# A change to a kernel

A Trainium2 kernel in raw Bass. Each change is traced through the code before it is run; then its result is given, and at the end why.

## The inputs

From the reference program:

~~~python
kernel_name = 'mk_macaron_d1_jaxref_r8_24705e'
_drawn_inputs = setup_inputs
def setup_inputs(seed: int=0):
    np.random.seed(seed)
    _w = jnp.asarray
    def _L0_attn_setup():
        import jax, jax.numpy as jnp
        import numpy as np
        D_MODEL = 128
        D_INNER = 256
        D_STATE = 16
        DT_RANK = 64
        D_CONV = 4
        EPS = 1e-05
        B_SZ, L = (2, 256)
        def _silu(x):
            return x * jax.nn.sigmoid(x)
        key = jax.random.key(seed)
        ks = jax.random.split(key, 8)
        s = 0.02
        inp = {'x': jax.random.normal(ks[0], (B_SZ, L, D_MODEL), jnp.float32), 'in_proj_w': jax.random.normal(ks[1], (D_MODEL, 2 * D_INNER), jnp.float32) * s, 'conv_w': jax.random.normal(ks[2], (D_INNER, 1, D_CONV), jnp.float32) * s, 'conv_b': jnp.zeros((D_INNER,), jnp.float32), 'x_proj_w': jax.random.normal(ks[3], (D_INNER, DT_RANK + 2 * D_STATE), jnp.float32) * s, 'dt_proj_w': jax.random.normal(ks[4], (DT_RANK, D_INNER), jnp.float32) * s, 'dt_proj_b': jax.random.normal(ks[5], (D_INNER,), jnp.float32) * s, 'A_log': jnp.log(jnp.broadcast_to(jnp.arange(1, D_STATE + 1, dtype=jnp.float32), (D_INNER, D_STATE))), 'D': jnp.ones((D_INNER,), jnp.float32), 'out_proj_w': jax.random.normal(ks[6], (D_INNER, D_MODEL), jnp.float32) * s, 'norm_w': jnp.ones((D_MODEL,), jnp.float32)}
        return inp
    _L0_attn_in = _L0_attn_setup()
    def _L0_ffn_setup():
        import jax, jax.numpy as jnp
        import numpy as np
        TOP_K = 2
        key = jax.random.key(seed)
        k0, k1, k2, k3 = jax.random.split(key, 4)
        B, T, C, E, F = (4, 256, 128, 8, 512)
        x = jax.random.normal(k0, (B, T, C), dtype=jnp.float32)
        gate_w = jax.random.normal(k1, (C, E), dtype=jnp.float32) * 0.02
        w1 = jax.random.normal(k2, (E, C, F), dtype=jnp.float32) * 0.02
        w2 = jax.random.normal(k3, (E, F, C), dtype=jnp.float32) * 0.02
        return {'x': x, 'gate_w': gate_w, 'w1': w1, 'w2': w2}
    _L0_ffn_in = _L0_ffn_setup()
    _d = {'L0_attn_x': _L0_attn_in['x'], 'L0_attn_in_proj_w': _L0_attn_in['in_proj_w'], 'L0_attn_conv_w': _L0_attn_in['conv_w'], 'L0_attn_conv_b': _L0_attn_in['conv_b'], 'L0_attn_x_proj_w': _L0_attn_in['x_proj_w'], 'L0_attn_dt_proj_w': _L0_attn_in['dt_proj_w'], 'L0_attn_dt_proj_b': _L0_attn_in['dt_proj_b'], 'L0_attn_A_log': _L0_attn_in['A_log'], 'L0_attn_D': _L0_attn_in['D'], 'L0_attn_out_proj_w': _L0_attn_in['out_proj_w'], 'L0_attn_norm_w': _L0_attn_in['norm_w'], 'L0_ffn_gate_w': _L0_ffn_in['gate_w'], 'L0_ffn_w1': _L0_ffn_in['w1'], 'L0_ffn_w2': _L0_ffn_in['w2']}
    _x0 = _d['L0_attn_x']
    _d['L0_attn_x'] = jax.random.normal(jax.random.fold_in(jax.random.key(seed), 1), (16, 256, 128), dtype=_x0.dtype)
    del _x0
    return _d
def setup_inputs(seed=0):
    import zlib
    import numpy as np
    out = dict(_drawn_inputs(seed))
    spreads = {'L0_attn_conv_b': (0.0, 0.8), 'L0_attn_D': (1.0, 0.6), 'L0_attn_norm_w': (1.0, 0.6)}
    factors = {'L0_attn_in_proj_w': 8.0,
     'L0_attn_conv_w': 8.0,
     'L0_attn_x_proj_w': 8.0,
     'L0_attn_dt_proj_w': 8.0,
     'L0_attn_dt_proj_b': 8.0,
     'L0_attn_A_log': 8.0,
     'L0_attn_out_proj_w': 8.0}
    for name, (base, spread) in spreads.items():
        noise = np.random.default_rng([zlib.crc32(name.encode()), seed]).standard_normal(out[name].shape)
        drawn = base * np.exp(spread * noise) if base else spread * noise
        out[name] = jnp.asarray(drawn.astype(out[name].dtype))
    for name, factor in factors.items():
        out[name] = (out[name] * factor).astype(out[name].dtype)
    return out
~~~

## The kernel

This version passes the check below. Parts that the changes do not touch are left out, as marked.

~~~python
import concourse.bass as bass
from concourse import mybir
from contextlib import ExitStack
F32 = mybir.dt.float32
F32R = mybir.dt.float32r
BF16 = mybir.dt.bfloat16
I32 = mybir.dt.int32
U32 = mybir.dt.uint32
ALU = mybir.AluOpType
ACT = mybir.ActivationFunctionType
P = 128
BATCH, SEQ, C = 16, 256, 128
E, F = 8, 512
DI, NST, RANK, TAPS = 256, 16, 64, 4
W_CHUNK = 2
EPS = 1e-5
RSQRT_GUESS = float(0x5F3759DF)
TILES = BATCH * SEQ // P
PAIR_TILES = 4
PAIRS = TILES // PAIR_TILES
SEQ_TILES = SEQ // P
TOK = PAIR_TILES * P
KF = F // P
HALVES = DI // P
XP = RANK + 2 * NST
BC = 2 * NST
UNITS = NST // 2
UNIT = 2 * HALVES * SEQ
FIRST_FULL, END_FULL, LAST = 2, PAIRS - 1, PAIRS + 1
SEQ_START = (1, 15)
TRANSPOSE, CONV, GATE, XPROJ, DTPROJ = range(5)
UNIT0 = 6
SCAN_LAG, SUM_LAG = 1, 3
YFIN = UNIT0 + UNITS + SUM_LAG
OUTP = YFIN + 1
SEQ_END = OUTP + 1
FRONT_PLACES = (TRANSPOSE, CONV, GATE, XPROJ, DTPROJ, *range(UNIT0, UNIT0 + UNITS), OUTP)
class Stages:
    def __init__(self, j, ffn1, ssm, ffn2, next_route):
        self.j, self.ffn1, self.ssm, self.ffn2 = j, ffn1, ssm, ffn2
        order = sorted([(e, 0, e) for e in range(E) if ffn1] + [(e + 1.5, 1, e) for e in range(E) if ffn2])
        self.steps = [(s, e) for _, s, e in order]
        lead = 0 if ffn1 else 2
        self.l1 = {2 * (i + lead): i for i in range(len(self.steps))}
        self.l2 = {slot + 3: i for slot, i in self.l1.items()}
        self.combine = {slot + 4: i for slot, i in self.l1.items()}
        self.routes = [(0, 2, 1, -2)] if ffn2 else []
        self.seq_norm = None
        if ffn1:
            last = [slot for slot, i in self.l1.items() if self.steps[i][0] == 0][-1]
            self.seq_norm = last + 5
            if next_route:
                self.routes.append((last + 2, last + 3, 0, 1))
        ends = [max(self.combine) + 1] + ([SEQ_START[1] + SEQ_END + 1] if ssm else [])
        self.slots = max(ends + [r[1] + 3 for r in self.routes] + [self.seq_norm + 1 if ffn1 else 0])
        full = not isinstance(j, int)
        self.ffn_before = 16 * j - 16 if full or j > 0 and j < LAST and j != 1 else {0: 0, 1: 8, LAST: 16 * PAIRS - 8}[j]
        self.routes_before = 2 * j - 1 if full or 0 < j < PAIRS and j != 1 else {0: 1, 1: 2, PAIRS: 14, LAST: 15}[j]
        self.seqs_before = 2 * j - 2 if full or j else 0
        self.front_before = 2 * self.routes_before + len(FRONT_PLACES) * self.seqs_before
        order = []
        for slot in range(self.slots):
            for r, (_, at, _, _) in enumerate(self.routes):
                if slot == at:
                    order.append(("rows", r))
                if slot == at + 1:
                    order.append(("logits", r))
            order += [(at, q) for q, at in self.seq_tasks(slot) if at in FRONT_PLACES]
        self.front_at = {use: n for n, use in enumerate(order)}
    def seq_tasks(self, slot):
        if not self.ssm:
            return []
        return [(q, slot - SEQ_START[q]) for q in range(2) if 0 <= slot - SEQ_START[q] <= SEQ_END]
    def front(self, *use):
        return self.front_before + self.front_at[use]
    def pair(self, stage):
        return self.j - (2 if stage else 0)
def some(count):
    return not isinstance(count, int) or count > 0
def macaron_mamba_moe(nc, x, in_proj_w, conv_w, conv_b, x_proj_w, dt_proj_w, dt_proj_b, A_log, D,
                      out_proj_w, norm_w, gate_w, w1, w2, out):
    ctx = ExitStack()
    with ctx:
        def sb(name, shape, dt=F32):
            return ctx.enter_context(nc.sbuf_tensor(name, shape, dt))
        def ps(name, shape):
            return ctx.enter_context(nc.psum_tensor(name, shape, F32))
        def sem(name):
            return ctx.enter_context(nc.semaphore(name))
# ... lines 90 to 103 left out
        d_sb = sb("d_sb", [P, HALVES])
        alog_sb = sb("alog_sb", [P, HALVES, NST])
        a_sb = sb("a_sb", [P, HALVES, NST])
        xproj_sb = sb("xproj_sb", [P, HALVES, XP])
        xbc_sb = sb("xbc_sb", [P, HALVES, 3, BC])
        dtproj_sb = sb("dtproj_sb", [RANK, DI])
        outproj_sb = sb("outproj_sb", [P, HALVES, C])
        ident = sb("ident", [P, P])
        pick = sb("pick", [3 * BC, BC, P], BF16)
        expert_ids = sb("expert_ids", [P, E])
# ... lines 114 to 128 left out
        logits = sb("logits", [P, PAIR_TILES, E])
# ... lines 130 to 153 left out
        NDA = 4
        dA = sb("dA", [P, NDA, 2, HALVES, SEQ])
        w1_sb = dA[:, :, :, :, :].rearrange("p u n h t -> p (u n h t)").rearrange("p (e f) -> p e f", e=E)
        NDBU = 3
        dBu = sb("dBu", [P, NDBU, 2, HALVES, SEQ])
        state = sb("state", [P, 2, 2, HALVES, SEQ])
        cs = sb("cs", [P, 2, 2, SEQ])
        prod = sb("prod", [P, 2, 2, HALVES, SEQ])
        yskip = sb("yskip", [P, HALVES, SEQ])
        yT = sb("yT", [P, HALVES, SEQ])
        hP = ps("hP", [P, 2, 2, TOK])
        oP = ps("oP", [P, PAIR_TILES, C])
        front = ps("front", [P, TOK])
        bP = ps("bP", [P, 2, SEQ])
        yP = ps("yP", [P, HALVES, SEQ])
        x0_in = sem("x0_in")
        x_in = sem("x_in")
# ... lines 171 to 173 left out
        w1_split = sem("w1_split")
        small_in = sem("small_in")
        ident_ready = sem("ident_ready")
        ident_zero = sem("ident_zero")
        a_exp_ready = sem("a_exp_ready")
        a_ready = sem("a_ready")
        ssm_weights_ready = sem("ssm_weights_ready")
        route_rows_ready = sem("route_rows_ready")
        seq_rows_ready = sem("seq_rows_ready")
        lnT_ready = sem("lnT_ready")
        front_full = sem("front_full")
        front_read = sem("front_read")
# ... lines 186 to 194 left out
        dA_ready = sem("dA_ready")
        bc3_ready = sem("bc3_ready")
        b_full = sem("b_full")
        b_read = sem("b_read")
        scan_done = sem("scan_done")
        prod_ready = sem("prod_ready")
        prod_done = sem("prod_done")
        sum_done = sem("sum_done")
        y_ready = sem("y_ready")
        out_done = sem("out_done")
        block = ctx.enter_context(nc.Block())
        SMALL_DMAS = 11
        def iterations(eng, body):
            body(Stages(0, True, False, False, True))
            body(Stages(1, True, True, False, True))
            with eng.Fori(FIRST_FULL, END_FULL) as j:
                body(Stages(j, True, True, True, True))
            body(Stages(PAIRS - 1, True, True, True, False))
            body(Stages(PAIRS, False, True, True, False))
            body(Stages(LAST, False, False, True, False))
        @block.sync
        def _(sp):
            sp.dma_start(x_all[:, 0:PAIR_TILES, :], x_rows[:, 0:PAIR_TILES, :]).then_inc(x0_in, 16)
            sp.dma_start(gate_sb[:, :], gate_w).then_inc(gate_in, 16)
            for c in range(E // W_CHUNK):
                es = slice(c * W_CHUNK, (c + 1) * W_CHUNK)
                sp.dma_start(w1_sb[:, es, :], w1[es].rearrange("e c f -> c e f")).then_inc(w1_in[c], 16)
                sp.dma_start(w2_sb[:, es, :, :], w2[es].rearrange("e (k p) c -> p e k c", p=P)).then_inc(w2_in[c], 16)
            sp.dma_start(x_all[:, PAIR_TILES:, :], x_rows[:, PAIR_TILES:, :]).then_inc(x_in, 16)
            def body(st):
                if st.ffn2:
                    sp.wait_ge(combined, st.ffn_before + len(st.steps))
                    t = st.pair(1) * PAIR_TILES
                    sp.dma_start(out_rows[:, bass.ds(t, PAIR_TILES), :],
                                 x_all[:, bass.ds(t, PAIR_TILES), :]).then_inc(out_done, 16)
            iterations(sp, body)
            sp.wait_ge(out_done, 16 * PAIRS)
        @block.gpsimd
        def _(pool):
            pool.memset(ident[:, :], 0.0).then_inc(ident_zero, 1)
            pool.wait_ge(ident_zero, 1)
            pool.affine_select(out=ident[:, :], in_=ident[:, :], compare_op=ALU.not_equal, fill=1.0,
                               base=0, pattern=[[-1, P]], channel_multiplier=1).then_inc(ident_ready, 1)
            pool.iota(expert_ids[:, :], [[1, E]], base=0, channel_multiplier=0,
                      allow_small_or_imprecise_dtypes=True).then_inc(ident_ready, 1)
            def body(st):
                for slot in range(st.slots):
                    for q, at in st.seq_tasks(slot):
                        if UNIT0 <= at - SCAN_LAG < UNIT0 + UNITS:
                            k = at - SCAN_LAG - UNIT0
                            u = (st.seqs_before + q) * UNITS + k
                            pool.wait_ge(scan_done, u + 1)
                            pool.wait_ge(front_read, st.front(UNIT0 + k, q) + 1)
                            if some(u - 1):
                                pool.wait_ge(sum_done, u - 1)
                            pool.tensor_tensor(prod[:, k % 2], state[:, k % 2],
                                               cs[:, k % 2].unsqueeze(2).broadcast_to([P, 2, HALVES, SEQ]),
                                               ALU.mult).then_inc(prod_ready, 1)
                            pool.wait_ge(prod_ready, u + 1)
                            pool.tensor_tensor(prod[:, k % 2, 0], prod[:, k % 2, 0], prod[:, k % 2, 1],
                                               ALU.add).then_inc(prod_done, 1)
            iterations(pool, body)
        @block.scalar
        def _(act):
            act.dma_start(inproj_sb[:, :], in_proj_w).then_inc(small_in, 16)
            act.dma_start(taps_sb[:, :, :], conv_w.rearrange("d o k -> (o d) k").partition_broadcast(P)).then_inc(small_in, 16)
            act.dma_start(normw_sb[:, :], norm_w.rearrange("(p o) -> p o", o=1)).then_inc(small_in, 16)
            with nc.allow_non_contiguous_dma(reason="vectors of 256 over partitions"):
                act.dma_start(convb_sb[:, :], conv_b.rearrange("(h p) -> p h", p=P)).then_inc(small_in, 16)
                act.dma_start(dtb_sb[:, :], dt_proj_b.rearrange("(h p) -> p h", p=P)).then_inc(small_in, 16)
                act.dma_start(d_sb[:, :], D.rearrange("(h p) -> p h", p=P)).then_inc(small_in, 16)
            act.dma_start(alog_sb[:, :, :], A_log.rearrange("(h p) n -> p h n", p=P)).then_inc(small_in, 16)
            act.dma_start(xproj_sb[:, :, :], x_proj_w.rearrange("(h p) n -> p h n", p=P)).then_inc(small_in, 16)
            act.dma_start(dtproj_sb[:, :], dt_proj_w).then_inc(small_in, 16)
            act.dma_start(outproj_sb[:, :, :], out_proj_w.rearrange("(h p) n -> p h n", p=P)).then_inc(small_in, 16)
            act.dma_start(xbc_sb[:, :, 0, :], x_proj_w[:, RANK:XP].rearrange("(h p) n -> p h n", p=P)).then_inc(small_in, 16)
            act.wait_ge(small_in, 16 * SMALL_DMAS)
            act.preload_act_table_set("natural_log_exp_and_others")
            act.activation(a_sb[:, :, :], alog_sb[:, :, :], ACT.Exp).then_inc(a_exp_ready, 1)
            def router_exp(r):
                act.preload_act_table_set("natural_log_exp_and_others")
                act.wait_ge(gap_ready, r + 1)
                act.activation(top_exp[:, :], top_gap[:, :], ACT.Exp).then_inc(gap_exp_ready, 1)
            def body(st):
                if isinstance(st.j, int) and st.j == 1:
                    act.wait_ge(a_ready, 1)
                for slot in range(st.slots):
                    if slot in st.l1:
                        i = st.l1[slot]
                        f = st.ffn_before + i
                        act.preload_act_table_set("gelu_and_others")
                        if some(f - 1):
                            act.wait_ge(o_full, f - 1)
                        for g in range(2):
                            act.wait_ge(h_full, 2 * f + g + 1)
                            act.activation(hT[:, i % 2, 2 * g:2 * g + 2, :], hP[:, g], ACT.Gelu).then_inc(gelu_done, 1)
                    for r, (_, at, _, _) in enumerate(st.routes):
                        if slot == at + 2:
                            router_exp(st.routes_before + r)
                    for q, at in st.seq_tasks(slot):
                        m = st.seqs_before + q
                        if at == CONV:
                            act.preload_act_table_set("silu_and_others")
                            act.wait_ge(front_full, st.front(at, q) + 1)
                            if some(m - 1):
                                act.wait_ge(y_ready, m - 1)
                            for h in range(HALVES):
                                ins = act.activation(xi[:, q, h, :], front[:, h * SEQ:(h + 1) * SEQ], ACT.Silu,
                                                     bias=convb_sb[:, h:h + 1])
                            ins.then_inc(front_read, 1)
                        if at == GATE:
                            act.preload_act_table_set("silu_and_others")
                            act.wait_ge(front_full, st.front(at, q) + 1)
                            act.activation(sres[:, q, :, :], front[:, :].rearrange("p (h t) -> p h t", h=HALVES),
                                           ACT.Silu).then_inc(front_read, 1)
                        if at == DTPROJ + 1:
                            act.preload_act_table_set("natural_log_exp_and_others")
                            act.wait_ge(sp_arg, 2 * m + 1)
                            act.activation(ez[:, :, :], zneg[:, :, :], ACT.Exp).then_inc(sp_act, 1)
                            act.wait_ge(sp_arg, 2 * m + 2)
                            act.activation(lnz[:, :, :], ez1[:, :, :], ACT.Ln).then_inc(sp_act, 1)
                        if UNIT0 <= at < UNIT0 + UNITS:
                            k = at - UNIT0
                            if k % 2 == 0:
                                act.preload_act_table_set("natural_log_exp_and_others")
                                if k == 0:
                                    act.wait_ge(delta_ready, m + 1)
                                for kk in (k, k + 1):
                                    u = m * UNITS + kk
                                    if some(u - NDA + 1):
                                        act.wait_ge(scan_done, u - NDA + 1)
                                    for n in range(2):
                                        for h in range(HALVES):
                                            ins = act.activation(dA[:, kk % NDA, n, h, 1:SEQ], delta[:, h, 1:SEQ], ACT.Exp,
                                                                 scale=a_sb[:, h, 2 * kk + n:2 * kk + n + 1])
                                    ins.then_inc(dA_ready, 1)
                            u = m * UNITS + k
                            act.wait_ge(front_full, st.front(at, q) + 1)
                            if some(u - 1):
                                act.wait_ge(prod_done, u - 1)
                            act.activation(cs[:, k % 2], front[:, :].rearrange("p (n t) -> p n t", n=2),
                                           ACT.Copy).then_inc(front_read, 1)
            router_exp(0)
            iterations(act, body)
        @block.vector
        def _(dve):
            def rsqrt(dst, src, eps):
                n = slice(0, src.shape[1])
                dve.tensor_scalar(rs_in[:, n], src, eps, None, ALU.add)
                dve.drain()
                dve.tensor_scalar(rs_int[:, n], rs_in[:, n].bitcast(I32), 1, None, ALU.logical_shift_right)
                dve.tensor_scalar(rs_half[:, n], rs_in[:, n], -0.5, None, ALU.mult)
                dve.drain()
                dve.tensor_scalar(dst.bitcast(I32), rs_int[:, n], -1.0, RSQRT_GUESS, ALU.mult, ALU.add)
                dve.drain()
                for _ in range(3):
# ... lines 351 to 353 left out
                    dve.drain()
                    dve.scalar_tensor_tensor(dst, rs_t[:, n], 1.5, dst, ALU.add, ALU.mult)
                    dve.drain()
            def mean_and_var(t0, n):
                dve.drain()
                for i in range(n):
                    dve.bn_stats(stats[:, i, :], x_all[:, bass.ds(t0 + i, 1), :].squeeze(1))
                dve.drain()
                for i in range(n):
                    dve.bn_aggr(moments[:, i, :], stats[:, i, :])
                dve.drain()
            def normalise(t0):
                mean_and_var(t0, PAIR_TILES)
                rsqrt(rstd[:, :], moments[:, :, 1], EPS)
                for i in range(PAIR_TILES):
                    ins = dve.tensor_scalar(route_rows[:, i, :], x_all[:, bass.ds(t0 + i, 1), :].squeeze(1),
                                            moments[:, i, 0:1], rstd[:, i:i + 1], ALU.subtract, ALU.mult)
                ins.then_inc(route_rows_ready, 1)
            def normalise_seqs(t0):
                xs = x_all[:, bass.ds(t0, PAIR_TILES), :]
                mean_and_var(t0, PAIR_TILES)
                rsqrt(rstd[:, :], moments[:, :, 1], EPS)
                dve.tensor_tensor(rms_in[:, :], rstd[:, :], rstd[:, :], ALU.mult)
                for i in range(PAIR_TILES):
                    dve.tensor_scalar(lrow[:, i, :], x_all[:, bass.ds(t0 + i, 1), :].squeeze(1),
                                      moments[:, i, 0:1], rstd[:, i:i + 1], ALU.subtract, ALU.mult)
                dve.drain()
                dve.tensor_tensor(rms_in[:, :], rms_in[:, :], moments[:, :, 1], ALU.mult)
                dve.tensor_tensor(xs, xs, lrow[:, :, :], ALU.add)
                dve.drain()
                rsqrt(rstd2[:, :], rms_in[:, :], EPS)
                for i in range(PAIR_TILES):
                    ins = dve.tensor_scalar(seq_rows[:, i, :], lrow[:, i, :], rstd2[:, i:i + 1], None, ALU.mult)
                ins.then_inc(seq_rows_ready, 1)
            def take_rows(s, use):
                dve.wait_ge(front_full, use + 1)
                dve.tensor_copy(lnT_hi[s][:, :], front[:, :])
                dve.tensor_copy(lnT[:, :], front[:, :]).then_inc(front_read, 1)
                dve.drain()
                dve.tensor_tensor(lnT_lo[s][:, :], lnT[:, :], lnT_hi[s][:, :].bitcast(F32), ALU.subtract).then_inc(lnT_ready, 1)
            def route(s, r, use):
                dve.wait_ge(front_full, use + 1)
                dve.tensor_copy(logits[:, :, :].rearrange("p t e -> p (t e)"),
                                front[:, 0:PAIR_TILES * E]).then_inc(front_read, 1)
                dve.drain()
                for i in range(PAIR_TILES):
                    dve.max(top[:, i, :], logits[:, i, :])
                dve.drain()
                dve.tensor_tensor(top_gap[:, :], top[:, :, 1], top[:, :, 0], ALU.subtract).then_inc(gap_ready, 1)
                for i in range(PAIR_TILES):
                    dve.max_index(top_at[:, i, :], top[:, i, :], logits[:, i, :])
                dve.drain()
                dve.tensor_copy(top_atf[:, :, :], top_at[:, :, 0:2])
                dve.wait_ge(gap_exp_ready, r + 1)
                dve.tensor_scalar(top_sum[:, :], top_exp[:, :], 1.0, None, ALU.add)
                dve.drain()
                dve.reciprocal(top_sum[:, :], top_sum[:, :])
                dve.drain()
                dve.tensor_scalar(top_w[:, :, 0], top_sum[:, :], 0.5, None, ALU.mult)
                dve.scalar_tensor_tensor(top_w[:, :, 1], top_exp[:, :], 0.5, top_sum[:, :], ALU.mult, ALU.mult)
                full = [P, PAIR_TILES, E]
                for k in range(2):
                    dve.tensor_tensor(onehot[:, k], expert_ids[:, :].unsqueeze(1).broadcast_to(full),
                                      top_atf[:, :, k:k + 1].broadcast_to(full), ALU.is_equal)
                dve.drain()
                for k in range(2):
                    dve.tensor_tensor(onehot[:, k], onehot[:, k], top_w[:, :, k:k + 1].broadcast_to(full), ALU.mult)
                dve.drain()
                dve.tensor_tensor(combine_w[s][:, :, :], onehot[:, 0], onehot[:, 1], ALU.add)
                dve.drain()
            def split_w1(c):
                es = slice(c * W_CHUNK, (c + 1) * W_CHUNK)
                dve.wait_ge(w1_in[c], 16)
                dve.tensor_copy(w1_hi[:, es, :], w1_sb[:, es, :])
                dve.drain()
                dve.tensor_tensor(w1_lo[:, es, :], w1_sb[:, es, :], w1_hi[:, es, :].bitcast(F32),
                                  ALU.subtract).then_inc(w1_split, 1)
# ... lines 431 to 434 left out
            dve.wait_ge(ident_ready, 2)
            route(0, 0, 1)
            for c in range(1, E // W_CHUNK):
                split_w1(c)
            dve.drain()
            def ssm_weights():
                dve.wait_ge(small_in, 16 * SMALL_DMAS)
                dve.tensor_scalar(inproj_sb[:, :], inproj_sb[:, :], normw_sb[:, 0:1], None, ALU.mult)
                dve.memset(xnT[:, 0:TAPS - 1], 0.0)
                dve.memset(dA[:, :, :, :, 0:1], 0.0)
                dve.drain()
                for k in range(TAPS):
                    dve.tensor_tensor(convw_sb[:, k, :], inproj_sb[:, 0:DI], taps_sb[:, :, k], ALU.mult)
                dve.tensor_copy(resw_sb[:, :], inproj_sb[:, DI:])
                for part in (1, 2):
                    dve.tensor_copy(xbc_sb[:, :, part, :], xbc_sb[:, :, 0, :])
                dve.wait_ge(ident_ready, 2)
                for part in range(3):
                    r = slice(part * BC, (part + 1) * BC)
                    dve.tensor_copy(pick[r], ident[r, r].unsqueeze(2).broadcast_to([BC, BC, P]))
                dve.drain()
                dve.wait_ge(a_exp_ready, 1)
                dve.tensor_scalar(a_sb[:, :, :], a_sb[:, :, :], -1.0, None, ALU.mult).then_inc(a_ready, 1)
            def body(st):
                if isinstance(st.j, int) and st.j == 0:
                    dve.wait_ge(x_in, 16)
                for slot in range(st.slots):
                    if slot in st.combine:
                        i = st.combine[slot]
                        s, e = st.steps[i]
                        t0 = st.pair(s) * PAIR_TILES
# ... lines 466 to 468 left out
                        for t in range(PAIR_TILES):
                            xt = x_all[:, bass.ds(t0 + t, 1), :].squeeze(1)
                            ins = dve.scalar_tensor_tensor(xt, oP[:, t, :], combine_w[s][:, t, e:e + 1], xt,
                                                           ALU.mult, ALU.add)
                        ins.then_inc(combined, 1)
                    for r, (norm, at, s, ahead) in enumerate(st.routes):
                        if slot == norm:
                            normalise((st.j + ahead) * PAIR_TILES)
                        if slot == at + 1:
                            take_rows(s, st.front("rows", r))
                        if slot == at + 2:
                            route(s, st.routes_before + r, st.front("logits", r))
                    if slot == st.seq_norm:
                        normalise_seqs(st.j * PAIR_TILES)
                    for q, at in st.seq_tasks(slot):
                        m = st.seqs_before + q
                        t0 = (st.j - 1) * PAIR_TILES + q * SEQ_TILES
                        xs = x_all[:, bass.ds(t0, SEQ_TILES), :]
# ... lines 487 to 504 left out
                        if at == DTPROJ + 1:
                            dve.wait_ge(front_full, st.front(DTPROJ, q) + 1)
                            for h in range(HALVES):
                                ins = dve.tensor_scalar(z[:, h, :], front[:, h * SEQ:(h + 1) * SEQ],
                                                        dtb_sb[:, h:h + 1], None, ALU.add)
                            ins.then_inc(front_read, 1)
                            dve.drain()
                            dve.scalar_tensor_tensor(zneg[:, :, :], z[:, :, :], -1.0, z[:, :, :], ALU.mult,
                                                     ALU.min).then_inc(sp_arg, 1)
                            dve.wait_ge(sp_act, 2 * m + 1)
                            dve.tensor_scalar(ez1[:, :, :], ez[:, :, :], 1.0, None, ALU.add).then_inc(sp_arg, 1)
                            dve.drain()
                            dve.scalar_tensor_tensor(ez[:, :, :], ez1[:, :, :], -1.0, ez[:, :, :], ALU.add, ALU.subtract)
                            dve.drain()
                            dve.wait_ge(sp_act, 2 * m + 2)
                            dve.tensor_tensor(lnz[:, :, :], lnz[:, :, :], ez[:, :, :], ALU.subtract)
                            dve.drain()
                            if some(m):
                                dve.wait_ge(dA_ready, m * UNITS)
                            dve.scalar_tensor_tensor(delta[:, :, :], z[:, :, :], 0.0, lnz[:, :, :], ALU.max,
                                                     ALU.add).then_inc(delta_ready, 1)
                            dve.drain()
                            dve.tensor_tensor(udx[:, :, :], delta[:, :, :], xi[:, q, :, :], ALU.mult)
                            dve.drain()
                        if UNIT0 <= at < UNIT0 + UNITS:
                            k = at - UNIT0
                            shape = [P, 2, HALVES, SEQ]
                            u = m * UNITS + k
                            dve.wait_ge(b_full, u + 1)
                            if some(u - NDBU + 1):
# ... lines 535 to 537 left out
                        if UNIT0 <= at - SCAN_LAG < UNIT0 + UNITS:
                            k = at - SCAN_LAG - UNIT0
                            u = m * UNITS + k
                            dve.wait_ge(b_read, u + 1)
                            dve.wait_ge(dA_ready, u + 1)
                            if some(u - 1):
                                dve.wait_ge(prod_done, u - 1)
                            dve.tensor_tensor_scan(state[:, k % 2].rearrange("p n h t -> p (n h t)"),
                                                   dA[:, k % NDA].rearrange("p n h t -> p (n h t)"),
                                                   dBu[:, k % NDBU].rearrange("p n h t -> p (n h t)"),
                                                   0.0, ALU.mult, ALU.add).then_inc(scan_done, 1)
                        if at == YFIN:
                            dve.wait_ge(sum_done, (m + 1) * UNITS)
                            for h in range(HALVES):
                                dve.scalar_tensor_tensor(yskip[:, h, :], xi[:, q, h, :], d_sb[:, h:h + 1], yP[:, h, :],
                                                         ALU.mult, ALU.add)
                            dve.drain()
                            dve.tensor_tensor(yT[:, :, :], yskip[:, :, :], sres[:, q], ALU.mult).then_inc(y_ready, 1)
                        if at == OUTP + 1:
                            dve.wait_ge(front_full, st.front(OUTP, q) + 1)
                            dve.tensor_tensor(xs, xs, front[:, 0:SEQ_TILES * C].rearrange("p (t c) -> p t c", c=C),
                                              ALU.add).then_inc(front_read, 1)
                            dve.drain()
            ssm_weights()
            dve.sem_inc(ssm_weights_ready, 1)
            iterations(dve, body)
        @block.tensor
        def _(pe):
            pe.wait_ge(ident_ready, 2)
            def transpose_rows(r, use):
                pe.wait_ge(route_rows_ready, r + 1)
                if some(use):
                    pe.wait_ge(front_read, use)
                for t in range(PAIR_TILES):
                    ins = pe.transpose(front[:, t * P:(t + 1) * P], route_rows[:, t, :], ident[:, :])
                ins.then_inc(front_full, 1)
            def router_logits(r, use):
                pe.wait_ge(front_read, use)
                pe.wait_ge(lnT_ready, r + 1)
                for t in range(PAIR_TILES):
                    ins = pe.matmul(front[:, t * E:(t + 1) * E], lnT[:, t * P:(t + 1) * P], gate_sb[:, :],
                                    start=True, stop=True)
                ins.then_inc(front_full, 1)
            transpose_rows(0, 0)
            pe.wait_ge(gate_in, 16)
            router_logits(0, 1)
            def body(st):
                if isinstance(st.j, int) and st.j == 1:
                    pe.wait_ge(ssm_weights_ready, 1)
                for slot in range(st.slots):
                    if slot in st.l1:
                        i = st.l1[slot]
                        s, e = st.steps[i]
                        f = st.ffn_before + i
                        first_use = isinstance(st.j, int) and st.j == 0
                        if first_use and e % W_CHUNK == 0:
                            pe.wait_ge(w1_split, e // W_CHUNK + 1)
                        for g in range(2):
                            if some(2 * f + g - 1):
                                pe.wait_ge(gelu_done, 2 * f + g - 1)
                            for k in range(2):
                                c0 = (2 * g + k) * P
                                pe.matmul(hP[:, g, k, :], w1_hi[:, e, c0:c0 + P], lnT_hi[s][:, :], start=True, stop=False)
                                pe.matmul(hP[:, g, k, :], w1_hi[:, e, c0:c0 + P], lnT_lo[s][:, :], start=False, stop=False)
                                ins = pe.matmul(hP[:, g, k, :], w1_lo[:, e, c0:c0 + P], lnT_hi[s][:, :], start=False, stop=True)
                            ins.then_inc(h_full, 1)
                    if slot in st.l2:
                        i = st.l2[slot]
                        s, e = st.steps[i]
                        f = st.ffn_before + i
                        if isinstance(st.j, int) and st.j == 0 and e % W_CHUNK == 0:
                            pe.wait_ge(w2_in[e // W_CHUNK], 16)
                        pe.wait_ge(gelu_done, 2 * f + 2)
# ... lines 611 to 614 left out
                                ins = pe.matmul(oP[:, t, :], hT[:, i % 2, k, t * P:(t + 1) * P], w2_sb[:, e, k, :],
                                                start=k == 0, stop=k == KF - 1)
                        ins.then_inc(o_full, 1)
                    for r, (_, at, _, _) in enumerate(st.routes):
                        if slot == at:
                            transpose_rows(st.routes_before + r, st.front("rows", r))
                        if slot == at + 1:
                            router_logits(st.routes_before + r, st.front("logits", r))
                    for q, at in st.seq_tasks(slot):
                        m = st.seqs_before + q
                        if at in FRONT_PLACES:
                            before = st.front(at, q)
                            if at >= UNIT0 and at < UNIT0 + UNITS:
                                u = m * UNITS + at - UNIT0
                                if at == UNIT0:
                                    pe.wait_ge(bc3_ready, m + 1)
# ... lines 631 to 638 left out
                            if at == TRANSPOSE:
                                pe.wait_ge(seq_rows_ready, st.j)
                                for t in range(SEQ_TILES):
                                    ins = pe.transpose(front[:, t * P:(t + 1) * P], seq_rows[:, q * SEQ_TILES + t, :], ident[:, :])
                            elif at == CONV:
                                for h in range(HALVES):
# ... lines 645 to 663 left out
                            elif at == OUTP:
                                pe.wait_ge(y_ready, m + 1)
                                for t in range(SEQ_TILES):
                                    for h in range(HALVES):
                                        ins = pe.matmul(front[:, t * C:(t + 1) * C], yT[:, h, t * P:(t + 1) * P],
                                                        outproj_sb[:, h, :], start=h == 0, stop=h == HALVES - 1)
                            else:
                                for n in range(2):
                                    ins = pe.matmul(front[:, n * SEQ:(n + 1) * SEQ], pick[:, NST + 2 * (at - UNIT0) + n, :],
                                                    bc3[:, :], start=True, stop=True)
                            ins.then_inc(front_full, 1)
                        k = at - UNIT0 - SUM_LAG
                        if 0 <= k < UNITS:
                            u = m * UNITS + k
                            if k == 0 and some(m):
                                pe.wait_ge(y_ready, m)
                            pe.wait_ge(prod_done, u + 1)
                            ins = pe.matmul(yP[:, :, :].rearrange("p h t -> p (h t)"), ident[:, :],
                                            prod[:, k % 2, 0].rearrange("p h t -> p (h t)"),
                                            start=k == 0, stop=k == UNITS - 1)
                            ins.then_inc(sum_done, 1)
            iterations(pe, body)
_INS = ["L0_attn_x", "L0_attn_in_proj_w", "L0_attn_conv_w", "L0_attn_conv_b", "L0_attn_x_proj_w",
        "L0_attn_dt_proj_w", "L0_attn_dt_proj_b", "L0_attn_A_log", "L0_attn_D", "L0_attn_out_proj_w",
        "L0_attn_norm_w", "L0_ffn_gate_w", "L0_ffn_w1", "L0_ffn_w2"]
def kernel(**inputs):
    import numpy as _np
    import concourse.bacc as _bacc
# ... lines 692 to 695 left out
    for name in _INS:
        a = _np.ascontiguousarray(inputs[name])
        arrays[f"in_{name}"] = a
        args.append(nc.dram_tensor(f"in_{name}", a.shape, _mybir.dt.from_np(a.dtype), kind="ExternalInput").ap())
    out = nc.dram_tensor("out", (BATCH, SEQ, C), F32, kind="ExternalOutput").ap()
    macaron_mamba_moe(nc, *args, out)
    r = _run(nc, [arrays], core_ids=[0])
    return r.results[0]["out"]
~~~

## The check

Each version is built for the chip and then run in the instruction-level simulator with its race detector on. The run must end, and the outputs must be finite and agree with the reference within bounds. A version can fail by a data race, a semaphore race, a deadlock, NaN or inf, wrong values, a read of memory that it has not written, or a refusal by the build. The simulator fills memory that was never written with NaN and refuses most reads of bytes that still belong to an earlier tile.

## Change 1, to the kernel above

~~~diff
--- before.py
+++ after.py
@@ -28,6 +28,7 @@
 UNIT = 2 * HALVES * SEQ
 FIRST_FULL, END_FULL, LAST = 2, PAIRS - 1, PAIRS + 1
 SEQ_START = (1, 15)
+SEQ_START_ONE_FFN = (1, 11)
 TRANSPOSE, CONV, GATE, XPROJ, DTPROJ = range(5)
 UNIT0 = 6
 SCAN_LAG, SUM_LAG = 1, 3
@@ -38,6 +39,8 @@
 class Stages:
     def __init__(self, j, ffn1, ssm, ffn2, next_route):
         self.j, self.ffn1, self.ssm, self.ffn2 = j, ffn1, ssm, ffn2
+        self.seq_start = SEQ_START if ffn1 and ffn2 else SEQ_START_ONE_FFN
+        self.pool_adds = ffn1 and ffn2
         order = sorted([(e, 0, e) for e in range(E) if ffn1] + [(e + 1.5, 1, e) for e in range(E) if ffn2])
         self.steps = [(s, e) for _, s, e in order]
         lead = 0 if ffn1 else 2
@@ -48,29 +51,27 @@
         self.seq_norm = None
         if ffn1:
             last = [slot for slot, i in self.l1.items() if self.steps[i][0] == 0][-1]
-            self.seq_norm = last + 5
+            self.seq_norm = last + 7
             if next_route:
                 self.routes.append((last + 2, last + 3, 0, 1))
-        ends = [max(self.combine) + 1] + ([SEQ_START[1] + SEQ_END + 1] if ssm else [])
-        self.slots = max(ends + [r[1] + 3 for r in self.routes] + [self.seq_norm + 1 if ffn1 else 0])
+        ends = [max(self.combine) + 1] + ([self.seq_start[1] + SEQ_END + 1] if ssm else [])
+        self.slots = max(ends + [r[1] + 4 for r in self.routes] + [self.seq_norm + 1 if ffn1 else 0])
         full = not isinstance(j, int)
         self.ffn_before = 16 * j - 16 if full or j > 0 and j < LAST and j != 1 else {0: 0, 1: 8, LAST: 16 * PAIRS - 8}[j]
         self.routes_before = 2 * j - 1 if full or 0 < j < PAIRS and j != 1 else {0: 1, 1: 2, PAIRS: 14, LAST: 15}[j]
         self.seqs_before = 2 * j - 2 if full or j else 0
+        self.added_before = 2 * UNITS * (j - 2)
         self.front_before = 2 * self.routes_before + len(FRONT_PLACES) * self.seqs_before
         order = []
         for slot in range(self.slots):
-            for r, (_, at, _, _) in enumerate(self.routes):
-                if slot == at:
-                    order.append(("rows", r))
-                if slot == at + 1:
-                    order.append(("logits", r))
+            order += [("rows", r) for r, route in enumerate(self.routes) if slot == route[1]]
             order += [(at, q) for q, at in self.seq_tasks(slot) if at in FRONT_PLACES]
+            order += [("logits", r) for r, route in enumerate(self.routes) if slot == route[1] + 2]
         self.front_at = {use: n for n, use in enumerate(order)}
     def seq_tasks(self, slot):
         if not self.ssm:
             return []
-        return [(q, slot - SEQ_START[q]) for q in range(2) if 0 <= slot - SEQ_START[q] <= SEQ_END]
+        return [(q, slot - self.seq_start[q]) for q in range(2) if 0 <= slot - self.seq_start[q] <= SEQ_END]
     def front(self, *use):
         return self.front_before + self.front_at[use]
     def pair(self, stage):
@@ -198,7 +199,7 @@
         b_read = sem("b_read")
         scan_done = sem("scan_done")
         prod_ready = sem("prod_ready")
-        prod_done = sem("prod_done")
+        prod_added = sem("prod_added")
         sum_done = sem("sum_done")
         y_ready = sem("y_ready")
         out_done = sem("out_done")
@@ -250,9 +251,10 @@
                             pool.tensor_tensor(prod[:, k % 2], state[:, k % 2],
                                                cs[:, k % 2].unsqueeze(2).broadcast_to([P, 2, HALVES, SEQ]),
                                                ALU.mult).then_inc(prod_ready, 1)
-                            pool.wait_ge(prod_ready, u + 1)
-                            pool.tensor_tensor(prod[:, k % 2, 0], prod[:, k % 2, 0], prod[:, k % 2, 1],
-                                               ALU.add).then_inc(prod_done, 1)
+                            if st.pool_adds:
+                                pool.wait_ge(prod_ready, u + 1)
+                                pool.tensor_tensor(prod[:, k % 2, 0], prod[:, k % 2, 0], prod[:, k % 2, 1],
+                                                   ALU.add).then_inc(prod_added, 1)
             iterations(pool, body)
         @block.scalar
         def _(act):
@@ -268,33 +270,36 @@
             act.dma_start(dtproj_sb[:, :], dt_proj_w).then_inc(small_in, 16)
             act.dma_start(outproj_sb[:, :, :], out_proj_w.rearrange("(h p) n -> p h n", p=P)).then_inc(small_in, 16)
             act.dma_start(xbc_sb[:, :, 0, :], x_proj_w[:, RANK:XP].rearrange("(h p) n -> p h n", p=P)).then_inc(small_in, 16)
-            act.wait_ge(small_in, 16 * SMALL_DMAS)
-            act.preload_act_table_set("natural_log_exp_and_others")
-            act.activation(a_sb[:, :, :], alog_sb[:, :, :], ACT.Exp).then_inc(a_exp_ready, 1)
+            loaded = [None]
+            def tables(name):
+                if loaded[0] != name:
+                    act.preload_act_table_set(name)
+                loaded[0] = name
             def router_exp(r):
-                act.preload_act_table_set("natural_log_exp_and_others")
+                tables("natural_log_exp_and_others")
                 act.wait_ge(gap_ready, r + 1)
                 act.activation(top_exp[:, :], top_gap[:, :], ACT.Exp).then_inc(gap_exp_ready, 1)
+            router_exp(0)
+            act.wait_ge(small_in, 16 * SMALL_DMAS)
+            act.activation(a_sb[:, :, :], alog_sb[:, :, :], ACT.Exp).then_inc(a_exp_ready, 1)
             def body(st):
+                loaded[0] = None
                 if isinstance(st.j, int) and st.j == 1:
                     act.wait_ge(a_ready, 1)
                 for slot in range(st.slots):
                     if slot in st.l1:
                         i = st.l1[slot]
                         f = st.ffn_before + i
-                        act.preload_act_table_set("gelu_and_others")
+                        tables("gelu_and_others")
                         if some(f - 1):
                             act.wait_ge(o_full, f - 1)
                         for g in range(2):
                             act.wait_ge(h_full, 2 * f + g + 1)
                             act.activation(hT[:, i % 2, 2 * g:2 * g + 2, :], hP[:, g], ACT.Gelu).then_inc(gelu_done, 1)
-                    for r, (_, at, _, _) in enumerate(st.routes):
-                        if slot == at + 2:
-                            router_exp(st.routes_before + r)
                     for q, at in st.seq_tasks(slot):
                         m = st.seqs_before + q
                         if at == CONV:
-                            act.preload_act_table_set("silu_and_others")
+                            tables("silu_and_others")
                             act.wait_ge(front_full, st.front(at, q) + 1)
                             if some(m - 1):
                                 act.wait_ge(y_ready, m - 1)
@@ -303,12 +308,12 @@
                                                      bias=convb_sb[:, h:h + 1])
                             ins.then_inc(front_read, 1)
                         if at == GATE:
-                            act.preload_act_table_set("silu_and_others")
+                            tables("silu_and_others")
                             act.wait_ge(front_full, st.front(at, q) + 1)
                             act.activation(sres[:, q, :, :], front[:, :].rearrange("p (h t) -> p h t", h=HALVES),
                                            ACT.Silu).then_inc(front_read, 1)
                         if at == DTPROJ + 1:
-                            act.preload_act_table_set("natural_log_exp_and_others")
+                            tables("natural_log_exp_and_others")
                             act.wait_ge(sp_arg, 2 * m + 1)
                             act.activation(ez[:, :, :], zneg[:, :, :], ACT.Exp).then_inc(sp_act, 1)
                             act.wait_ge(sp_arg, 2 * m + 2)
@@ -316,7 +321,7 @@
                         if UNIT0 <= at < UNIT0 + UNITS:
                             k = at - UNIT0
                             if k % 2 == 0:
-                                act.preload_act_table_set("natural_log_exp_and_others")
+                                tables("natural_log_exp_and_others")
                                 if k == 0:
                                     act.wait_ge(delta_ready, m + 1)
                                 for kk in (k, k + 1):
@@ -331,10 +336,12 @@
                             u = m * UNITS + k
                             act.wait_ge(front_full, st.front(at, q) + 1)
                             if some(u - 1):
-                                act.wait_ge(prod_done, u - 1)
+                                act.wait_ge(prod_ready, u - 1)
                             act.activation(cs[:, k % 2], front[:, :].rearrange("p (n t) -> p n t", n=2),
                                            ACT.Copy).then_inc(front_read, 1)
-            router_exp(0)
+                    for r, (_, at, _, _) in enumerate(st.routes):
+                        if slot == at + 3:
+                            router_exp(st.routes_before + r)
             iterations(act, body)
         @block.vector
         def _(dve):
@@ -476,8 +483,6 @@
                             normalise((st.j + ahead) * PAIR_TILES)
                         if slot == at + 1:
                             take_rows(s, st.front("rows", r))
-                        if slot == at + 2:
-                            route(s, st.routes_before + r, st.front("logits", r))
                     if slot == st.seq_norm:
                         normalise_seqs(st.j * PAIR_TILES)
                     for q, at in st.seq_tasks(slot):
@@ -541,7 +546,7 @@
                             dve.wait_ge(b_read, u + 1)
                             dve.wait_ge(dA_ready, u + 1)
                             if some(u - 1):
-                                dve.wait_ge(prod_done, u - 1)
+                                dve.wait_ge(prod_ready, u - 1)
                             dve.tensor_tensor_scan(state[:, k % 2].rearrange("p n h t -> p (n h t)"),
                                                    dA[:, k % NDA].rearrange("p n h t -> p (n h t)"),
                                                    dBu[:, k % NDBU].rearrange("p n h t -> p (n h t)"),
@@ -558,6 +563,9 @@
                             dve.tensor_tensor(xs, xs, front[:, 0:SEQ_TILES * C].rearrange("p (t c) -> p t c", c=C),
                                               ALU.add).then_inc(front_read, 1)
                             dve.drain()
+                    for r, (_, at, s, _) in enumerate(st.routes):
+                        if slot == at + 3:
+                            route(s, st.routes_before + r, st.front("logits", r))
             ssm_weights()
             dve.sem_inc(ssm_weights_ready, 1)
             iterations(dve, body)
@@ -592,6 +600,8 @@
                         first_use = isinstance(st.j, int) and st.j == 0
                         if first_use and e % W_CHUNK == 0:
                             pe.wait_ge(w1_split, e // W_CHUNK + 1)
+                        if e == 0:
+                            pe.wait_ge(lnT_ready, st.routes_before + s)
                         for g in range(2):
                             if some(2 * f + g - 1):
                                 pe.wait_ge(gelu_done, 2 * f + g - 1)
@@ -618,8 +628,6 @@
                     for r, (_, at, _, _) in enumerate(st.routes):
                         if slot == at:
                             transpose_rows(st.routes_before + r, st.front("rows", r))
-                        if slot == at + 1:
-                            router_logits(st.routes_before + r, st.front("logits", r))
                     for q, at in st.seq_tasks(slot):
                         m = st.seqs_before + q
                         if at in FRONT_PLACES:
@@ -677,11 +685,19 @@
                             u = m * UNITS + k
                             if k == 0 and some(m):
                                 pe.wait_ge(y_ready, m)
-                            pe.wait_ge(prod_done, u + 1)
-                            ins = pe.matmul(yP[:, :, :].rearrange("p h t -> p (h t)"), ident[:, :],
-                                            prod[:, k % 2, 0].rearrange("p h t -> p (h t)"),
-                                            start=k == 0, stop=k == UNITS - 1)
+                            if st.pool_adds:
+                                pe.wait_ge(prod_added, st.added_before + q * UNITS + k + 1)
+                            else:
+                                pe.wait_ge(prod_ready, u + 1)
+                            states = 1 if st.pool_adds else 2
+                            for n in range(states):
+                                ins = pe.matmul(yP[:, :, :].rearrange("p h t -> p (h t)"), ident[:, :],
+                                                prod[:, k % 2, n].rearrange("p h t -> p (h t)"),
+                                                start=k == 0 and n == 0, stop=k == UNITS - 1 and n == states - 1)
                             ins.then_inc(sum_done, 1)
+                    for r, (_, at, _, _) in enumerate(st.routes):
+                        if slot == at + 2:
+                            router_logits(st.routes_before + r, st.front("logits", r))
             iterations(pe, body)
 _INS = ["L0_attn_x", "L0_attn_in_proj_w", "L0_attn_conv_w", "L0_attn_conv_b", "L0_attn_x_proj_w",
         "L0_attn_dt_proj_w", "L0_attn_dt_proj_b", "L0_attn_A_log", "L0_attn_D", "L0_attn_out_proj_w",
~~~

### Trace

1. Hunks in order.
- Constants: adds `SEQ_START_ONE_FFN = (1, 11)`.
- `Stages`: `seq_start`, `pool_adds`, `seq_norm` at last+7, `slots` with r[1]+4, `added_before`; logits move to route[1]+2, after the slot's seq tasks.
- Semaphores: `prod_done` becomes `prod_added`.
- Pool: the add into `prod[:, k % 2, 0]` runs only under `st.pool_adds`.
- ACT: `tables()` caches the table load; `router_exp(0)` precedes the A exponent; `router_exp` moves to at+3, at the slot's end; `cs` waits `prod_ready`.
- DVE: the scan waits `prod_ready`; `route` moves to at+3, at the slot's end.
- PE: new wait on `lnT_ready` when e == 0; logits at at+2; the `yP` sum waits on either semaphore and takes one or two matmuls.

2. Which stages take which path? PAIRS = 8. Stages 2..6 (loop) and 7 have both FFNs, so `pool_adds` is true; stages 1 and 8 carry the sequence work without it. Pool and PE test the same flag.

3. `prod_added` counts. Stage 2 has `added_before` = 16*(2-2) = 0, and its first sum waits for 1. Its last, q=1 k=7, waits for 16. Stage 3 starts at 16 and waits for 17; stage 7 starts at 80 and ends at 96. Six stages of 16 adds make 96. Stage 8 never waits on it. The counts agree.

4. `prod_ready` counts. One increment per unit in every stage, so u+1 means the multiply of unit u has completed. `cs[:, k % 2]` and `state[:, k % 2]` are read only by that multiply. Their next writers wait `prod_ready, u - 1`, which covers unit u-2, the previous owner of the slot. The add never reads them, so dropping the wait on it loses nothing.

5. Is `prod` overwritten early? The multiply of u waits `sum_done, u - 1`, so the sum of u-2 is complete. With the add on, that sum waited for `prod_added`; without it, for `prod_ready, u + 1`. The add itself still waits on its multiply's semaphore, as the Trainium skill's GPSIMD page demands between dependent Pool instructions on different cores. With the add off, adjacent multiplies touch opposite halves. Closed.

6. Accumulation in `yP`. Without the add there are sixteen matmuls: start at k=0, n=0 and stop at k=7, n=1. `yP` is 2*256*4 = 2048 bytes, one bank. Only one start occurs per sequence, and the next sequence waits `y_ready, m` first. Both states enter the sum, so the value is the same up to rounding.

7. The shorter offset in stages 1 and 8. q=0 has TRANSPOSE at slot 1, units 7..14, scans 8..15, sums 10..17, YFIN 18, OUTP 19. q=1 has TRANSPOSE 11, CONV 12, GATE 13, XPROJ 14, DTPROJ 15, its reader 16, units 17..24, scans 18..25, sums 20..27, YFIN 28. Unit numbers stay in order on every engine.

8. Does q=1 overwrite single buffers q=0 still needs? `delta` is written in slot 16 after `dve.wait_ge(dA_ready, m * UNITS)`, hence after all of q=0's exponentials. `udx` is written by DVE in slot 16; its consumer, dBu, last ran for q=0 in slot 14 on the same queue, with `dve.drain()` between the two. `bc3`'s writer is left out; q=0's last printed read of it, in slot 14, is issued before q=1's XPROJ matmuls, and the skill's PSUM page says matmuls start and complete in program order. `xi` and `sres` are indexed by q, and CONV's `y_ready, m - 1` for q=1 needs only earlier stages. `yP` is protected by `y_ready`: q=0's YFIN is slot 18, q=1's first sum slot 20.

9. Does `front` form a cycle there? In slot 19 of stage 1, PE issues OUTP for q=0, then unit 2 of q=1, then logits (last = 14, rows at 17, logits 19, route 20). Unit 2's use needs OUTP read by DVE in slot 20. DVE's slot 19 needs `b_full` for unit 2; the printed remainder puts the `b` work around the omitted lines 631 to 638, whose exact order cannot be read. In slot 20 DVE reads OUTP, ACT copies unit 2, PE finishes logits and goes to unit 3. DVE's dBu for unit 3 then needs its `b_full`, scan 2 follows, and `route` reads logits. Only after that does unit 3's `front` use fill.

10. ACT in slot 20 copies unit 3 before `router_exp`. Is that circular with `route`'s wait on `gap_exp_ready`? `route` increments `front_read` and `gap_ready` before that wait, so unit 3's matmul and its copy proceed, then the exponential runs. The copy's `prod_ready` wait concerns unit 1, whose scan was in slot 19. No cycle.

11. Rows in slot 17: unit 0 of q=1 follows rows, and DVE takes rows in slot 18. Before that DVE needs only slot 17's `b_full` and slot 18's combine, whose `o_full` comes from PE slot 17 ahead of rows. It resolves.

12. The route order in full stages. Rows 2, take_rows 3, logits 4 after XPROJ, route 5. `front_at` lists rows, seq tasks, logits, as PE issues them. DTPROJ in slot 5 follows logits; its DVE reader is in slot 6, after `route`. The late route has rows 29, logits 31, route 32; OUTP of q=1 is slot 33. `combine_w[1]` is ready in slot 5, before first use at slot 8; `combine_w[0]` is rewritten at slot 32, after the last s=0 combine at slot 30.

13. The first l1 of FFN2 sits in slot 4, now ahead of the logits whose `lnT_ready` wait used to protect `lnT_hi[1]` and `lnT_lo[1]`. Is this a race? The added line waits `st.routes_before + s`. Stage 2 has 3 routes before, so s=1 waits for 4, which is route index 3. s=0 waits for 3, the previous stage's last route. Stage 0 waits 1; stage 8 waits 15; stage 9 waits 16. Each matches the producer's count, given the prologue's own take_rows, partly in omitted lines and required by `router_logits(0, 1)`. The reverse hazard closes too: `take_rows` waits for transposes issued behind all older l1 matmuls.

14. `normalise_seqs` at last+7: 33 in full stages, 21 in stages 0 and 1, after the last s=0 combine (30, 18). In stage 1, q=1's TRANSPOSE read of `seq_rows` is slot 11; that slot's `front` chain is consumed well before. `slots` is 35 and 31, so all places are run.

15. Table cache. `loaded[0] = None` at each body start makes the loop body reload on its first use. Every Gelu, Silu, Exp and Ln is preceded by its `tables` call; Copy, by the skill's ScalarE page, is in every set. The A exponent follows `router_exp(0)` with the right set. `route(0, 0, 1)` precedes `ssm_weights`, so DVE's waits come in ACT's new order.

16. Weighing. No fault was found. The riskiest new access is PE's slot-4 read of `lnT_hi[1]`, closed by `pe.wait_ge(lnT_ready, st.routes_before + s)`; the next is the tighter `front` interleaving at slots 17 to 20, which unwinds by hand apart from the omitted order around `bP`. The forecast is a pass.

Verdict before the run: it passes the check (chance of passing: 87 in 100).

### Result

The version passed the check.

## Why change 1 passed

A near version failed with a data race:

~~~text
RaceCondition: Single-core race (core 0)
READ(lnT_lo1) without proper synchronization with prior op WRITE(lnT_lo1) which is DVE instruction #421, but this READ is only synchronized with DVE instructions through #420.
Prior Instruction I-2582 : DVE TensorTensor out=[dt.float32r@lnT_lo1_set:[[512, 128], [1, 512]]] in=[dt.float32@lnT_set:[[512, 128], [1, 512]], dt.float32@lnT_hi1_set:[[512, 128], [1, 512]]] op=AluOpType.subtract  update:S[lnT_ready]++1
[cut]
~~~

From that version to this one:

~~~diff
--- before.py
+++ after.py
@@ -601,4 +601,6 @@
                         if first_use and e % W_CHUNK == 0:
                             pe.wait_ge(w1_split, e // W_CHUNK + 1)
+                        if e == 0:
+                            pe.wait_ge(lnT_ready, st.routes_before + s)
                         for g in range(2):
                             if some(2 * f + g - 1):
~~~

The easiest break was moving the logits. `router_logits` holds `pe.wait_ge(lnT_ready, r + 1)`; at `at + 1`, slot 3 for the FFN2 route, it stood ahead of FFN2's first l1 matmuls in slot 4. The change issues it at `at + 2`, at the end of slot 4, so that wait now comes behind those matmuls.

The added `if e == 0:` with `pe.wait_ge(lnT_ready, st.routes_before + s)` restores the order. In stage 2 `routes_before` is 3, so s=1 waits for 4, the increment of route index 3.

The near version lacks exactly these two lines. Its message names the write: the `subtract` into `lnT_lo1` that updates `lnT_ready`, DVE instruction #421, with the READ synchronized only through #420. The reader is not named; it is likely the matmul with `lnT_lo[s][:, :]` at s=1, e=0. The partial order likely comes from `front_read`, which `take_rows` increments on the copy into `lnT`, before the subtraction.

The rule comes from the message and the code: a read must be ordered after the write itself, and a semaphore raised by an earlier DVE instruction does not cover it.

On a chip. No chip run of this version is shown, and a pass in the simulator leaves that open.

The trace in hindsight. The forecast was right, and step 13 decided it: it saw the lost cover and recounted the new wait. Recounted, its values 4, 3, 1, 15 and 16 agree with `routes_before`.

Step 16 is off: "The riskiest new access is PE's slot-4 read of `lnT_hi[1]`". The message names `lnT_lo1`; the copy into `lnT_hi` precedes the one that raises `front_read`.

Step 9 rested on the left-out order around `bP`, and step 8 on a left-out `bc3` writer; the pass settles both for the simulator. Step 13's prologue count also leaned on left-out lines.

Step 5's appeal to the GPSIMD page does not fit: that rule is for partitions which a different core wrote, while the multiply and the add cover the same 128 partitions from the same start. Step 14's 31 slots hold for stage 1 but not for stage 0; stage 0 has 22, which still covers its `seq_norm` at 21.

To carry over. When a change moves a block later on an engine's queue, list the waits inside it and check each access that now runs ahead of them; a semaphore raised before the producer's last write does not cover that write.
